# A change to a kernel

A Trainium2 kernel in Tile for eight cores. Each change is traced through the code before it is run; then its result is given, and at the end why.

## The inputs

From the reference program:

~~~python
kernel_name = 'mk_adj_preln_d4_adj_128_52b722'
~~~

The reference program's inputs, by name, type and shape, before any split over the cores:

~~~text
x: bfloat16 [3327, 128]
adj: bfloat16 [3327, 3327]
L0_gnn_Wq: bfloat16 [1024, 128]
L0_gnn_Wk: bfloat16 [1024, 128]
L0_gnn_Wv: bfloat16 [1024, 128]
L0_gnn_Wo: bfloat16 [128, 1024]
L1_gnn_embed: bfloat16 [128, 128]
L1_gnn_layer: bfloat16 [256, 128]
L1_gnn_embed_bias: bfloat16 [128]
L1_gnn_layer_bias: bfloat16 [128]
L2_gnn_weight: bfloat16 [128, 128]
L2_gnn_bias: bfloat16 [128]
L3_gnn_W_in: bfloat16 [128, 128]
L3_gnn_W_out: bfloat16 [128, 128]
~~~

## The kernel

This version passes the check below. Parts that the changes do not touch are left out, as marked.

~~~python
import math
import concourse.bass as bass
from concourse import mybir
from concourse.masks import make_identity
BF = mybir.dt.bfloat16
FP = mybir.dt.float32
A = mybir.AluOpType
F = mybir.ActivationFunctionType
AX = mybir.AxisListType
N = 3327
NB = 416
MT = 26
RL = 448
HS = 16
BLK = [(512 * i, 512) for i in range(6)] + [(3072, 256)]
GT = RL * 128 + 3328
SCALE = 128 ** -0.5
QK_BOUND = 20.0
ADJ_BOUND = 20.0
ROW_BOUND = 10.0
H1 = 1.0 - 34 * 2.0 ** -24
HA = 1.0 - 4 * 2.0 ** -24
LOGS = "natural_log_exp_and_others"
def input_shard_spec():
    return {}
def kernel(tc, ins, outs):
# ... lines 27 to 29 left out
    def pool(name, bufs, **kw):
        cm = tc.tile_pool(name=name, bufs=bufs, **kw)
        return cm, cm.__enter__()
# ... lines 33 to 37 left out
    accs = [psA.tile([128, 512], FP, name=f"acc{i}") for i in range(2)]
    par = [0]
    qpl, kpl = (dram.tile([8, GT], BF, name=n) for n in ("qpl", "kpl"))
    vfl = dram.tile([GT * 8], BF, name="vfl")
    exo = dram.tile([8, 16, 128], FP, name="exo")
    opl = dram.tile([9, 53376], FP, name="opl")
    edr = [dram.tile([8, 128, MT * w // 8], BF, name=f"edr{b}") for b, (_, w) in enumerate(BLK)]
    def S3(dt=FP):
        if dt == FP:
            return psS.tile([128, 3, 512], FP, name="S")
        return psS.tile([128, 3, 1024], BF, name="S")
    def aux(dt=FP):
        t = accs[1 - par[0]]
        return t[:] if dt == FP else t[:].bitcast(BF)
    cur = {}
# ... lines 53 to 59 left out
    ident = const.tile([128, 128], BF, name="ident")
    WoT = const.tile([128, 8, 128], BF, name="WoT")
    xo = const.tile([104, 4, 128], BF, name="xo")
    x1 = const.tile([104, 4, 128], FP, name="x1")
    mhalf = const.tile([128, 4], FP, name="mhalf")
    att_cm, att = pool("att", 1)
    V_sb = att.tile([128, HS, MT, 9], BF, name="V_sb")
# ... lines 67 to 72 left out
    def eprep_load(b, eng=nc.sync):
        n0, w = BLK[b]
        r = w // 8
        an = esp.tile([64, 3328], BF, name="an52", bufs=1)
# ... lines 77 to 85 left out
    def eprep_part(b, t0, t1):
        r = BLK[b][1] // 8
        st = {}
        def tr(i0, i1):
            if i0 == t0:
                st["ps"] = aux(BF)
                if t0 == 0:
                    mine[b] = esp.tile([128, MT, r], BF, name="mine")
            av = an52[b][:].rearrange("n (p t) -> n t p", t=MT)
            for i in range(i0, i1):
                nc.tensor.transpose(st["ps"][:, r * (i - t0):r * (i - t0) + r], av[:r, i, :], ident[:r, :r])
        def ex():
            nc.scalar.activation(mine[b][:, t0:t1, :].rearrange("p t n -> p (t n)"), st["ps"][:, :(t1 - t0) * r], F.Exp, scale=2.0)
        return [lambda i=i: tr(i, min(i + 3, t1)) for i in range(t0, t1, 3)] + [ex]
    def bcast(parts):
        with tc.collective(replica_groups=[list(range(8))], shared_outs=[p[0] for p in parts], sems=len(parts)) as cc:
            for p, recv in zip(parts, cc.sems):
                inc = cc.remote_dma_broadcast_einops(p[1], p[2], remote_sem=recv, repeat=p[3])
                cc.wait_inc(recv, inc if isinstance(inc, int) else 16, acquire=[p[0]])
    def flat(m):
        return m.rearrange("p t n -> p (t n)")
    def eprep_send(b):
        bcast([(edr[b][:], edr[b][:], flat(mine[b][:]), "R p f -> S R p f")])
    def next_head():
        bcast([(exo[:], exo[:], cur["ob0"][:16, 0:128], "R p f -> S R p f")])
        nc.sync.dma_start(out=opl[:, 53232:53360], in_=exo[bass.ds(nc.s_assert_within(pid + 1 - is7, 0, 7), 1), 0:9, :].rearrange("a h n -> (a h) n"))
    def new_E(b):
        r = BLK[b][1] // 8
        return ebp.tile([128, 8 * MT * 64], BF, name="E")[:, :8 * MT * r].rearrange("p (r t n) -> p r t n", r=8, t=MT)
    def load_E(b):
        E = new_E(b)
        nc.sync.dma_start(out=E.rearrange("p r t n -> p r (t n)"), in_=edr[b][:, :, :].rearrange("r p f -> p r f"))
        return E
    def load_heads(s):
        K = kq.tile([128, 3328], BF, name="K")
        Q = kq.tile([128, 3328], BF, name="Q")
        nc.vector.memset(K[:, 3327:3328], 0.0)
        nc.vector.memset(Q[:, 3327:3328], 0.0)
        Vr = kq.tile([128, 4, MT * 8], BF, name="Vr")
# ... lines 125 to 134 left out
    with tc.tile_pool(name="pro", bufs=1) as pro, tc.tile_pool(name="pro2", bufs=3) as pro2, tc.tile_pool(name="pro3", bufs=6) as pro3:
        xr = pro.tile([112, 4, 128], BF, name="xr")
# ... lines 137 to 139 left out
        for wname in ("L0_gnn_Wk", "L0_gnn_Wq", "L0_gnn_Wv"):
            wn[wname] = pro2.tile([128, 8, 128], BF, name="wn")
# ... lines 142 to 146 left out
        WN = ("L0_gnn_Wk", "L0_gnn_Wq", "L0_gnn_Wv")
# ... lines 148 to 151 left out
        z = pro.tile([128, 256], BF, name="z")
# ... lines 153 to 155 left out
        for wi, wname in enumerate(WN):
            wt = pro.tile([128, 1024], BF, name=wname + "T")
# ... lines 158 to 169 left out
        hT = pro.tile([128, 4, 112], BF, name="hT")
        def make_hT(a0, a1):
            ps = aux(BF)
            for a in range(a0, a1):
                nc.tensor.transpose(ps[:, a * 112:a * 112 + 112], hb[:, a, :], ident[:112, :112])
            nc.vector.tensor_copy(hT[:, a0:a1, :].rearrange("p a r -> p (a r)"), ps[:, 112 * a0:112 * a1])
        make_hT(0, 1)
        E = new_E(0)
        m0 = mine[0]
        bcast([(E[:, :, 0:7, :], E[:, :, 0:7, :].rearrange("p r t n -> p r (t n)"), flat(m0[:, 0:7, :]), "R p f -> S p R f")])
        def store_nat(wi, a, nat):
            r0 = 112 * a if a < 3 else loc3
            if wi < 2:
                dst = (kpl, qpl)[wi]
                nc.sync.dma_start(out=dst[:, bass.ds(r0 * 128, 112 * 128)].rearrange("h (r w) -> r h w", w=128), in_=nat[:].rearrange("p (h w) -> p h w", h=8))
            else:
                nc.sync.dma_start(out=vfl[bass.ds(r0 * 1024, 112 * 1024)].rearrange("(r f) -> r f", f=1024), in_=nat[:])
        for wi, wname in enumerate(WN):
# ... lines 188 to 190 left out
            nat = pro3.tile([112, 1024], BF, name="nat")
# ... lines 192 to 195 left out
            store_nat(wi, 0, nat)
        layernorm_relu(nc, pro, xr[:], 112, "p1", mhalf, range(1, 4), hb)
        par[0] = 0
        make_hT(1, 4)
# ... lines 200 to 207 left out
        KQ = load_heads(0)
        natq = {}
        def project_steps(a):
            steps = []
            for wi, wname in enumerate(WN):
                for hf in range(2):
                    def mm(wi=wi, wname=wname, hf=hf):
                        p = aux()
                        if hf == 0:
                            natq[wi] = pro3.tile([112, 1024], BF, name="nat")
                        nc.tensor.matmul(p[:112, :], hT[:, a, :], wT[wname][:, 512 * hf:512 * hf + 512], start=True, stop=True)
                        nc.vector.tensor_copy(natq[wi][:, 512 * hf:512 * hf + 512], p[:112, :])
                        if hf == 1:
                            store_nat(wi, a, natq[wi])
                    steps.append([mm, lambda: None, lambda: None])
            return steps
        def zero_tails():
            for dst in (qpl, kpl):
                nc.sync.dma_start(out=dst[:, 416 * 128:].rearrange("h (p f) -> p h f", p=29), in_=z[:29, None, :].broadcast_to([29, 8, 256]))
            for i in range(2):
                nc.sync.dma_start(out=vfl[416 * 1024 + i * 29696:416 * 1024 + (i + 1) * 29696].rearrange("(p f) -> p f", f=256), in_=z[:116, :])
        nblk = len(BLK)
        blocks = [(s, b) for s in range(4) for b in range(nblk)]
        cur.update({"E": {}, "KQ": {}, "fill": [], "batch": []})
        def put_ob(rows, w, stores):
            ob = obp.tile([128, 512], FP, name="ob")
            nc.vector.tensor_copy(ob[:rows, :w], accs[par[0]][:rows, :w])
            for dst, src in stores:
                cur["dma"] = nc.sync.dma_start(out=dst, in_=ob[src])
            return ob
        def block_groups(k):
            s, b = blocks[k]
            n0, w = BLK[b]
            r = w // 8
            acc = accs[k % 2]
            tw_ = 512 // w
            units = [(tp, h) for tp in range(MT // tw_) for h in range(4)]
            G = (len(units) + 2) // 3
            def make(gi):
                grp = units[3 * gi:3 * gi + 3]
                L = len(grp)
                g = {}
                def qk():
                    K, Q = cur["KQ"][s]
                    Kv = K[:].rearrange("e (p t) -> e t p", t=MT)
                    S = g["S"] = S3()
                    for j in range(tw_):
                        for i, (tp, h) in enumerate(grp):
                            nc.tensor.matmul(S[:, i, w * j:w * j + w], Kv[32 * h:32 * h + 8, tw_ * tp + j, :], Q[32 * h:32 * h + 8, n0:n0 + w], start=True, stop=True)
                def soft():
                    E = cur["E"][k]
                    Pg = pb.tile([128, 3, 512], BF, name="Pg")
                    g["act"] = nc.scalar.activation(Pg[:, :L, :], g["S"][:, :L, :], F.Exp, scale=SCALE)
                    Pm = g["P"] = pb.tile([128, 3, 512], BF, name="Pm")
                    a = 0
                    while a < L:
                        tp = grp[a][0]
                        e = a
                        while e < L and grp[e][0] == tp:
                            e += 1
                        for j in range(tw_):
                            nc.vector.tensor_tensor(
                                Pm[:, a:e, w * j:w * j + w].rearrange("p k (r n) -> p k r n", n=r), Pg[:, a:e, w * j:w * j + w].rearrange("p k (r n) -> p k r n", n=r),
                                E[:, None, :, tw_ * tp + j, :].broadcast_to([128, e - a, 8, r]), A.mult)
                        a = e
                def pv():
                    for j in range(tw_):
                        for i, (tp, h) in enumerate(grp):
                            t = tw_ * tp + j
                            nc.tensor.matmul(acc[32 * h:32 * h + 9, :w], V_sb[:, 4 * s + h, t, :], g["P"][:, i, w * j:w * j + w], start=(t == 0), stop=(t == MT - 1), tile_position=(0, 32 * h))
                    if gi == G - 1:
                        nn = min(w, N - n0)
                        ob = put_ob(128, w, [(opl[:, 3327 * (4 * s + h) + n0:3327 * (4 * s + h) + n0 + nn], (slice(32 * h, 32 * h + 9), slice(0, nn))) for h in range(4)])
                        if k == 0:
                            cur["ob0"] = ob
                g.update(qk=qk, soft=soft, pv=pv, k=k, left=G - 1 - gi, first=gi == 0)
                return g
            return [make(gi) for gi in range(G)]
        def run_fill(left):
            batch = cur["batch"]
            if not batch and cur["fill"]:
                if callable(cur["fill"][0]):
                    cur["fill"].pop(0)()
                    return
                if len(cur["fill"][0]) <= left:
                    batch = cur["batch"] = list(cur["fill"].pop(0))
            if batch:
                batch.pop(0)()
        def begin_block(k):
            if k >= nblk - 1 and k + 1 < len(blocks):
                cur["E"][k + 1] = load_E(blocks[k + 1][1])
        pend = []
        def run_blocks(ks, fills, drain):
            def do_pv():
                g = pend.pop(0)
                par[0] = g["k"] % 2
                if g["first"]:
                    assert not cur["batch"], g["k"]
                    cur["fill"][:0] = fills(g["k"])
                g["pv"]()
                run_fill(g["left"])
            for k in ks:
                groups = block_groups(k)
                begin_block(k)
                for g in groups:
                    g["qk"]()
                    g["soft"]()
                    if k == 0 and g["first"]:
                        after_first(g["act"])
                    cur["act"] = g.get("act")
                    pend.append(g)
# ... lines 319 to 323 left out
        NOP = [lambda: None]
        def store_E(b):
            nc.sync.dma_start(out=edr[b][:, :, :].rearrange("r p f -> p r f"), in_=cur["E"][b].rearrange("p r t n -> p r (t n)"))
        def send_direct(b):
            E = cur["E"][b]
            bcast([(E, E.rearrange("p r t n -> p r (t n)"), flat(mine[b][:]), "R p f -> S p R f")])
# ... lines 330 to 332 left out
        def fetch(b):
            cur["E"][b] = load_E(b)
        def after_first(inst):
            with tc.issue_after(inst.ins):
                late_part[-1]()
            E = cur["E"][0][:, :, 7:26, :]
            bcast([(E, E.rearrange("p r t n -> p r (t n)"), flat(m0[:, 7:26, :]), "R p f -> S p R f")])
        def epr(b):
            return [eprep_part(b, 0, 13) + NOP * 2, eprep_part(b, 13, 26) + NOP]
        def make_table(b, first=False):
            h0, h1 = epr(b)
            return [h0, h1] + ([lambda: send_direct(b)] if b == 1 else [lambda: eprep_send(b)]) + ([lambda: eprep_load(b + 1)] if b + 1 < nblk else []) + ([lambda: fetch(b)] if b > 1 else [])
# ... lines 345 to 348 left out
        def fills0(k):
            return side if k == 0 else [next_head] if k == 1 else []
# ... lines 351 to 355 left out
    adjT = late.tile([104, 32, NB], BF, name="adjT")
    adjc = late.tile([104, 32, NB], BF, name="adjc")
    ans = {}
    def own_rows(a):
        an = late.tile([128, 3584], BF, name="an")
        nc.vector.memset(an[:104, 3327:3328], 0.0)
        if a < 3:
            nc.sync.dma_start(out=an[:104, :N], in_=adj[bass.ds(pid * 416 + 104 * a, 104), :])
        else:
            nc.sync.dma_start(out=an[:103, :N], in_=adj[bass.ds(pid * 416 + 312, 103), :])
            nc.sync.dma_start(out=an[103:104, :N], in_=adj[bass.ds(lastrow, 1), :])
        ans[a] = an
    def adjT_piece(a, q):
        st = {}
        def tr(i):
            if i == 0:
                st["ps"] = aux(BF)
            nc.tensor.transpose(st["ps"][:104, 104 * i:104 * i + 104], ans[a][:104, (q + i) * 104:(q + i) * 104 + 104], ident[:104, :104])
            if i == 7:
                nc.vector.tensor_copy(adjT[:, q:q + 8, 104 * a:104 * a + 104], st["ps"][:104, :832].rearrange("p (q n) -> p q n", q=8))
        return [lambda i=i: tr(i) for i in range(8)]
    def load_adjc():
        nc.gpsimd.memset(adjc[:, 31, :], 0.0)
        fl = ins["adj"][:, :].flatten()
        win = fl[bass.ds(pid * 416, 3326 * N)].rearrange("(m q) -> m q", q=N)
        nc.sync.dma_start(out=adjc[:, 0:31, :], in_=win[0:3224, 0:416].rearrange("(q p) n -> p q n", p=104))
        nc.sync.dma_start(out=adjc[:102, 31, :], in_=win[3224:3326, 0:416])
        nc.sync.dma_start(out=adjc[102:103, 31, 0:415], in_=fl[bass.ds(pid * 416 + 3326 * N, 415)][None, :])
    def load_wo():
        wo = late.tile([128, 128, 8], BF, name="wo", tag="wo")
        nc.sync.dma_start(out=wo[:], in_=ins["L0_gnn_Wo"][:, :].rearrange("o (w h) -> o w h", h=8))
        for a in range(3):
            nc.sync.dma_start(out=xo[:, a, :], in_=x[bass.ds(pid * 416 + 104 * a, 104), :])
        nc.sync.dma_start(out=xo[:103, 3, :], in_=x[bass.ds(pid * 416 + 312, 103), :])
        nc.sync.dma_start(out=xo[103:104, 3, :], in_=x[bass.ds(lastrow, 1), :])
        wobox[0] = wo
    wobox = [None]
    def wo_steps():
        st = {}
        def tr(h):
            if h == 0:
                st["ps"] = aux(BF)
            nc.tensor.transpose(st["ps"][:, h * 128:h * 128 + 128], wobox[0][:, :, h], ident[:])
            if h == 7:
                nc.vector.tensor_copy(WoT[:].rearrange("p h w -> p (h w)"), st["ps"])
        return [lambda h=h: tr(h) for h in range(8)]
    lost = {}
    def l0_read(a):
        on = late.tile([104, 9, 128], FP, name="on", tag="on")
        nc.sync.dma_start(out=on[:], in_=opl[:, bass.ds(pid * 16 + 104 * a * 128, 104 * 128)].rearrange("h (p w) -> p h w", w=128))
        rden = late.tile([104, 128], FP, name="rden")
        nc.vector.reciprocal(rden[:], on[:, 8, :])
        nn = late.tile([104, 8, 128], BF, name="nn")
        nc.vector.tensor_tensor(nn[:], on[:, 0:8, :], rden[:, None, :].broadcast_to([104, 8, 128]), A.mult)
        lost[a] = nn
    def l0_steps(a):
        st = {}
        def tr(h):
            if h == 0:
                st["ps"] = aux(BF)
            nc.tensor.transpose(st["ps"][:, 104 * h:104 * h + 104], lost[a][:, h, :], ident[:104, :104])
            if h == 7:
                st["OT"] = late.tile([128, 8, 104], BF, name="OT")
                nc.vector.tensor_copy(st["OT"][:].rearrange("p h r -> p (h r)"), st["ps"][:, :832])
        def mm(h):
            if h == 0:
                st["ps"] = aux()
            nc.tensor.matmul(st["ps"][:104, :128], st["OT"][:, h, :], WoT[:, h, :], start=(h == 0), stop=(h == 7))
            if h == 7:
                nc.vector.tensor_tensor(x1[:, a, :], xo[:, a, :], st["ps"][:104, :128], A.add)
        return [lambda h=h: tr(h) for h in range(8)] + [lambda h=h: mm(h) for h in range(8)]
    stats = late.tile([128, 4], BF, name="stats")
    nc.vector.memset(stats[:, 0:3], 0.0)
    nc.vector.memset(stats[:, 3:4], -1e30)
    rowmax = late.tile([104, 4], BF, name="rowmax")
    foldb = {}
    def new_fold():
        foldb[0] = late.tile([128, 2304], BF, name="fold", tag="on")
    planes = {}
    def fold_steps(P, src, w, dst):
        def halve(i):
            if i == 0:
                new_fold()
            fold = foldb[0]
            n = w >> (i + 1)
            a = src()[:P, 0:n] if i == 0 else fold[:P, 0:n]
            b = src()[:P, n:2 * n] if i == 0 else fold[:P, n:2 * n]
            if i == 0:
                bits = src()[:P, 0:w].bitcast(mybir.dt.int16)
                nc.vector.tensor_scalar(bits, bits, 0x7FFF, None, A.bitwise_and)
            nc.vector.tensor_tensor(fold[:P, 0:n], a, b, A.max)
        def last():
            nc.vector.tensor_reduce(dst, foldb[0][:P, 0:w >> 3], axis=AX.X, op=A.max)
        return [[lambda i=i: halve(i) for i in range(3)] + [last]]
    def row_steps(a):
        st = {}
        def first():
            new_fold()
            nc.vector.tensor_tensor(foldb[0][:104, 0:1664], ans[a][:104, 0:1664], ans[a][:104, 1663:3327], A.max)
        def halve(n):
            fold = foldb[0]
            nc.vector.tensor_tensor(fold[:104, 0:n], fold[:104, 0:n], fold[:104, n:2 * n], A.max)
        def last():
            nc.vector.tensor_reduce(rowmax[:, a:a + 1], foldb[0][:104, 0:208], axis=AX.X, op=A.max)
        return [[first, lambda: halve(832), lambda: halve(416), lambda: halve(208), last]]
    def load_plane(i):
        t = planes[i] = late.tile([128, 3584], BF, name="an")
        nc.sync.dma_start(out=t[:], in_=(qpl, kpl)[i][:, 0:RL * 128].rearrange("h (p f) -> h p f", p=16))
    stat8 = late.tile([128, 8, 4], BF, name="stat8")
    smax = late.tile([128, 4], BF, name="smax")
    sone = late.tile([1, 4], FP, name="sone")
    cmp = late.tile([1, 4], FP, name="cmp")
    flag = late.tile([1, 1], mybir.dt.int32, name="flag")
    def stat_local():
        nc.vector.tensor_reduce(stats[:104, 2:3], rowmax[:], axis=AX.X, op=A.max)
        nrow = late.tile([104, 4], BF, name="nrow")
        nc.vector.tensor_scalar(nrow[:], rowmax[:], -1.0, None, A.mult)
        nc.vector.tensor_reduce(stats[:104, 3:4], nrow[:], axis=AX.X, op=A.max)
    def stat_gather():
        bcast([(stat8[:], stat8[:], stats[:], "R p f -> S p R f")])
        nc.vector.tensor_reduce(smax[:], stat8[:].rearrange("p r c -> p c r"), axis=AX.X, op=A.max)
    def stat_flag():
        ps = aux(BF)
        for c in range(4):
            nc.tensor.transpose(ps[0:1, 128 * c:128 * c + 128], smax[:, c:c + 1], ident[:])
        nc.vector.tensor_reduce(sone[:], ps[0:1, 0:512].rearrange("p (c m) -> p c m", c=4), axis=AX.X, op=A.max)
        nc.vector.tensor_tensor(cmp[:, 0:1], sone[:, 0:1], sone[:, 1:2], A.mult)
        nc.vector.tensor_scalar(cmp[:, 0:1], cmp[:, 0:1], 8.0 * SCALE, QK_BOUND, A.mult, A.is_gt)
        nc.vector.tensor_scalar(cmp[:, 1:2], sone[:, 2:3], ADJ_BOUND, None, A.is_gt)
        nc.vector.tensor_scalar(cmp[:, 2:3], sone[:, 3:4], ROW_BOUND, None, A.is_gt)
        nc.vector.tensor_reduce(cmp[:, 3:4], cmp[:, 0:3], axis=AX.X, op=A.add)
        nc.vector.tensor_copy(flag[:], cmp[:, 3:4])
    tw = Tail(tc, ins, const)
    tw.mh = mhalf
    ones = late.tile([104, 1], BF, name="ones")
    nc.vector.memset(ones[:], 1.0)
    degs = [late.tile([104, 4], FP, name=f"deg{i}") for i in range(2)]
    def deg_steps(i, a):
        st = {}
        def mm(q0):
            if q0 == 0:
                st["ps"] = aux()
            for q in range(q0, q0 + 4):
                nc.tensor.matmul(st["ps"][:104, 0:1], (adjT, adjc)[i][:, q, 104 * a:104 * a + 104], ones[:], start=(q == 0), stop=(q == 31))
            if q0 == 28:
                nc.vector.tensor_copy(degs[i][:, a:a + 1], st["ps"][:104, 0:1])
        return [lambda q=q: mm(q) for q in range(0, 32, 4)] + NOP
    def deg_finish():
        tw.res = []
        for deg in degs:
            mk = tw.ts(deg, 0.0, None, A.is_gt)
            dg = tw.tt(tw.tt(deg, mk), tw.ts(mk, -1.0, 1.0, A.mult, A.add), A.add)
            tw.res.append(tw.rec(dg))
# ... lines 509 to 516 left out
    def later(fn):
        def go():
            with tc.issue_after(cur["dma"].ins):
                fn()
        return go
# ... lines 522 to 545 left out
    with tc.If(unsafe > 0):
        with tc.tile_pool(name="slow", bufs=1) as sp:
            def slow_tile(o, n0, K8, V1, dst):
                q8 = sp.tile([8, 128], BF, name="q8")
                nc.sync.dma_start(out=q8[:], in_=qpl[:, bass.ds(nc.s_assert_within(o + n0, 0, RL * 128), 128)])
                ad = sp.tile([128, 3328], BF, name="ad")
                nc.sync.dma_start(out=ad[:, :N], in_=adj[bass.ds(n0, 128), :])
                lg = sp.tile([128, 3328], FP, name="lg")
                for c0 in range(0, 7, 3):
                    S = S3()
# ... lines 556 to 561 left out
                mx = sp.tile([128, 1], FP, name="mx")
                nc.vector.tensor_reduce(mx[:], lg[:, :N], axis=AX.X, op=A.max)
                nc.vector.tensor_scalar(mx[:], mx[:], -2.0, None, A.mult)
                P = sp.tile([128, 3328], BF, name="P")
                nc.vector.memset(P[:, N:], 0.0)
                nc.scalar.activation(P[:, :N], lg[:, :N], F.Exp, bias=mx[:, 0:1], scale=2.0)
                PT = sp.tile([128, MT, 128], BF, name="PT")
# ... lines 569 to 576 left out
                ob = sp.tile([16, 128], FP, name="ob")
                nc.vector.tensor_copy(ob[:9, :], accs[0][:9, :128])
                nc.sync.dma_start(out=dst, in_=ob[:9, :])
            def slow_kv(o):
                K8 = sp.tile([8, 3328], BF, name="K8")
                nc.sync.dma_start(out=K8[:, :N], in_=kpl[:, bass.ds(o, N)])
                Vn = sp.tile([128, MT, 8], BF, name="Vn")
                nc.sync.dma_start(out=Vn[:], in_=vfl[bass.ds(o * 8, 3328 * 8)].rearrange("(t p e) -> p t e", p=128, e=8))
                V1 = sp.tile([128, MT, 9], BF, name="V1")
                nc.vector.memset(V1[:, :, 8:9], 1.0)
                nc.vector.tensor_copy(V1[:, :, 0:8], Vn[:])
                return K8, V1
            with tc.For_i(0, 16) as j:
                o = nc.s_assert_within(off0 + j * 3327, 0, 112 + 15 * 3327)
                K8, V1 = slow_kv(o)
                with tc.For_i(0, MT) as t:
                    n0 = nc.s_assert_within(t * 128 - ((t + 7) >> 5), 0, 3199)
                    slow_tile(o, n0, K8, V1, opl[:, bass.ds(nc.s_assert_within(j * 3327 + n0, 0, 53104), 128)])
            o = off0 + 16 * 3327
            K8, V1 = slow_kv(o)
            slow_tile(o, 0, K8, V1, opl[:, 16 * 3327:16 * 3327 + 128])
            for a in range(3):
                l0_read(a)
                for fn in l0_steps(a):
                    fn()
    def l0_tail():
        on = late.tile([104, 9, 128], FP, name="on", tag="on")
        src = opl[:, bass.ds(pid * 16 + 312 * 128, 104 * 128)].rearrange("h (p w) -> p h w", w=128)
        nc.sync.dma_start(out=on[:, 4:9, :], in_=src[:, 4:9, :])
        nc.scalar.dma_start(out=on[:, 0:4, :], in_=src[:, 0:4, :])
        nn = late.tile([104, 8, 128], BF, name="nn")
        OT = late.tile([128, 8, 104], BF, name="OT")
        S = S3()
        rden = late.tile([104, 128], FP, name="rden")
        nc.scalar.activation(rden[:], on[:, 8, :], F.Ln)
        nc.scalar.activation(rden[:], rden[:], F.Exp, scale=-1.0)
        for i in (1, 0):
            nc.vector.tensor_tensor(nn[:, 4 * i:4 * i + 4, :], on[:, 4 * i:4 * i + 4, :], rden[:, None, :].broadcast_to([104, 4, 128]), A.mult)
            ps = accs[i][:].bitcast(BF)
            for h in range(4):
                nc.tensor.transpose(ps[:, 104 * h:104 * h + 104], nn[:, 4 * i + h, :], ident[:104, :104])
            dst = OT[:, 4 * i:4 * i + 4, :].rearrange("p h r -> p (h r)")
            if i:
                nc.scalar.copy(dst, ps[:, :416])
            else:
                nc.vector.tensor_copy(dst, ps[:, :416])
            for h in range(4 * i, 4 * i + 4):
                nc.tensor.matmul(S[:104, 0, :128], OT[:, h, :], WoT[:, h, :], start=(h == 4), stop=(h == 3))
        nc.vector.tensor_tensor(x1[:, 3, :], xo[:, 3, :], S[:104, 0, :128], A.add)
    tw.run(out, S3, accs, ident, mhalf, x1, adjT, adjc, l0_tail)
    for cm in (late_cm, psA_cm, psS_cm, const_cm, dram_cm):
        cm.__exit__(None, None, None)
def layernorm_relu(nc, pool, xin, P, tag, mhalf, sel=range(4), h=None):
    a0, a1 = sel[0], sel[-1] + 1
    st = pool.tile([P, 4, 6], FP, name=tag + "st")
    ag = pool.tile([P, 4, 2], FP, name=tag + "ag")
    for a in sel:
        nc.vector.bn_stats(st[:, a, :], xin[:, a, :])
    for a in sel:
        nc.vector.bn_aggr(ag[:, a, :], st[:, a:a + 1, :])
    ve = pool.tile([P, 4], FP, name=tag + "ve")
    nc.vector.tensor_scalar(ve[:, a0:a1], ag[:, a0:a1, 1], 1e-5, None, A.add)
    rstd = pool.tile([P, 4], FP, name=tag + "rstd")
    nc.gpsimd.tensor_tensor(rstd[:, a0:a1], ve[:, a0:a1], mhalf[:P, a0:a1], A.pow)
    y = pool.tile([P, 4, 128], FP, name=tag + "y")
    for a in sel:
        nc.vector.tensor_scalar(y[:, a, :], xin[:, a, :], ag[:, a, 0:1], rstd[:, a:a + 1], A.subtract, A.mult)
    if h is None:
        h = pool.tile([P, 4, 128], BF, name=tag + "h")
    nc.vector.tensor_scalar(h[:, a0:a1, :], y[:, a0:a1, :], 0.0, None, A.max)
    return h
class Tail:
    P = 104
    MN = 1.0 - 0.004
    def __init__(self, tc, ins, const):
        self.tc, self.nc, self.ins, self.const = tc, tc.nc, ins, const
        self.pool = const
        self.uid = 0
    def sm(self):
        self.uid += 1
        return self.pool.tile([self.P, 4], FP, name=f"s_{self.uid}")
    def big(self, n, d=FP, w=128):
        self.uid += 1
        return self.pool.tile([self.P, 4, w], d, name=f"{n}_{self.uid}", tag=f"big_{n}")
    def ts(self, a, s1, s2, o0, o1=None):
        r = self.sm()
        if o1 is None:
            self.nc.vector.tensor_scalar(r[:], a[:], s1, None, o0)
        else:
            self.nc.vector.tensor_scalar(r[:], a[:], s1, s2, o0, o1)
        return r
    def tt(self, a, b, o=A.mult):
        r = self.sm()
        self.nc.vector.tensor_tensor(r[:], a[:], b[:], o)
        return r
    def stt(self, a, s, b, o0, o1):
        r = self.sm()
        self.nc.vector.scalar_tensor_tensor(r[:], a[:], s, b, o0, o1)
        return r
    def rec(self, a):
        r = self.sm()
        self.nc.vector.reciprocal(r[:], a[:])
        return r
    def bc(self, s):
        return s[:, :, None].broadcast_to([self.P, 4, 128])
    def b4(self, b):
        return b[:self.P, None, :].broadcast_to([self.P, 4, 128])
    def y4(self, y):
        return y[:self.P, 0:1].broadcast_to([self.P, 4])
    def rnorm(self, ss, floor):
        c = self.ts(ss, floor, None, A.max)
        r = self.sm()
        self.nc.gpsimd.tensor_tensor(r[:], c[:], self.mh[:self.P, :], A.pow)
        return r, self.tt(c, r)
    def act(self, v, f, **kw):
        r = self.sm()
        self.last = self.nc.scalar.activation(r[:], v[:], f, **kw)
        return r
    def preload_tanh(self, after):
        d = self.sm()
        self.nc.scalar.activation(d[:, 0:1], after[:self.P, 3:4], F.Tanh, bias=1.0, scale=0.0)
    def preload_logs(self):
        with self.tc.issue_after(self.last.ins):
            self.nc.scalar.preload_act_table_set(LOGS)
    SMALL = 1e-6
    def artanh2(self, c, cc, om):
        lc = self.act(c, F.Ln)
        lcc = self.act(cc, F.Ln)
        m = self.act(om, F.Ln)
        self.last_m = self.last
        n = self.act(lcc, F.Exp, scale=0.5)
        r = self.act(lc, F.Exp, scale=-0.5)
        p = self.act(n, F.Ln, bias=1.0)
        return self.stt(p, 2.0, m[:], A.mult, A.subtract), r
    def artanh2_sq(self, ss, hi2):
        c = self.ts(ss, self.SMALL, None, A.max)
        cc = self.ts(ss, self.SMALL, hi2, A.max, A.min)
        om = self.ts(cc, -1.0, 1.0, A.mult, A.add)
        l, r = self.artanh2(c, cc, om)
        return self.stt(l, 0.5, r[:], A.mult, A.mult)
    def artanh2_om(self, om, hi2):
        cr = self.ts(om, -1.0, 1.0, A.mult, A.add)
        omc = self.ts(om, 1.0 - hi2, 1.0 - self.SMALL, A.max, A.min)
        c = self.ts(cr, self.SMALL, None, A.max)
        cc = self.ts(cr, self.SMALL, hi2, A.max, A.min)
        l, r = self.artanh2(c, cc, omc)
        return self.stt(l, 0.5, r[:], A.mult, A.mult)
    def hyper(self, o, ss, mul, b1, eps, top=None):
        y2, omy = b1
        with self.tc.issue_after(self.last.ins), self.tc.issue_after(self.last_m.ins):
            self.preload_tanh(ss)
        r, n = self.rnorm(ss, 1e-30)
        db = self.sm()
        self.nc.vector.tensor_tensor(db[:], o[:, :, 128], o[:, :, 129], A.add)
        th = self.act(self.tt(mul, n), F.Tanh)
        self.preload_logs()
        if top is not None:
            th = self.ts(th, top, None, A.min)
        gm = self.tt(th, r)
        x2 = self.tt(th, th)
        t = self.stt(gm, 2.0, db[:], A.mult, A.mult)
        d = self.stt(x2, y2[:self.P, 0:1], t[:], A.mult, A.add)
        rd = self.rec(self.ts(d, 1.0, eps, A.add, A.max))
        cB = self.ts(x2, -1.0, 1.0, A.mult, A.add)
        cA = self.stt(t, 1.0, self.y4(y2), A.add, A.add)
        k = self.tt(cA, gm)
        c2 = self.tt(cB, rd)
        om = self.ts(c2, omy[:self.P, 0:1], None, A.mult)
        c1 = self.tt(k, rd)
        return c1, c2, om
    def layernorm_relu(self, x, h, sel=range(4)):
        nc, P = self.nc, self.P
        self.uid += 1
        a0, a1 = sel[0], sel[-1] + 1
        st = self.pool.tile([P, 4, 6], FP, name=f"lnst{self.uid}")
        ag = self.pool.tile([P, 4, 2], FP, name=f"lnag{self.uid}")
        rl = self.big(f"lnrl{len(sel)}")
        for a in sel:
            nc.vector.bn_stats(st[:, a, :], x[:, a, :])
        for a in sel:
            nc.vector.bn_aggr(ag[:, a, :], st[:, a:a + 1, :])
        lv = self.sm()
        rstd = self.sm()
        nc.scalar.activation(lv[:, a0:a1], ag[:, a0:a1, 1], F.Ln, bias=self.eps5[:P, 0:1])
        nc.scalar.activation(rstd[:, a0:a1], lv[:, a0:a1], F.Exp, scale=-0.5)
        for a in sorted(sel, key=lambda a: (a % 2, a)):
            nc.vector.tensor_scalar(rl[:, a, :], x[:, a, :], ag[:, a, 0:1], 0.0, A.subtract, A.max)
        for a in sel:
            if a < 2:
                nc.vector.tensor_scalar(h[:, a, :], rl[:, a, :], rstd[:, a:a + 1], None, A.mult)
            else:
                nc.scalar.mul(h[:, a, :], rl[:, a, :], rstd[:, a:a + 1])
    def sumsq(self, a, r=None, sel=range(4)):
        r = self.sm() if r is None else r
        w = self.big("sqw")
        for i in sel:
            self.nc.scalar.activation(w[:, i, :], a[:, i, 0:128], F.Square, accum_out=r[:, i:i + 1])
        return r
    def lincomb(self, dst, o, c1, b, c2, plus=None):
        nc, P = self.nc, self.P
        t2 = self.big("lc2")
        if plus is None:
            nc.vector.tensor_tensor(t2[:], self.b4(b), self.bc(c2), A.mult)
            for a in range(4):
                nc.vector.scalar_tensor_tensor(dst[:, a, :], o[:, a, 0:128], c1[:, a:a + 1], t2[:, a, :], A.mult, A.add)
            return
        for a in range(4):
            nc.scalar.mul(t2[:, a, :], b[:P, :], c2[:, a:a + 1])
        t3 = self.big("lc3")
        for a in range(4):
            nc.vector.scalar_tensor_tensor(t3[:, a, :], o[:, a, 0:128], c1[:, a:a + 1], plus[:, a, :], A.mult, A.add)
        for a in (0, 2):
            nc.vector.tensor_tensor(dst[:, a:a + 2, :], t2[:, a:a + 2, :], t3[:, a:a + 2, :], A.add)
    def load_weights(self):
        nc, const, P = self.nc, self.const, self.P
        def load_w(name, rows):
            t = const.tile([128, rows // 128, 128], BF, name=name + "sb")
            nc.sync.dma_start(out=t[:], in_=self.ins[name][:, :].rearrange("(a p) d -> p a d", p=128))
            return t
        self.emb = load_w("L1_gnn_embed", 128)
        self.lay = load_w("L1_gnn_layer", 256)
        self.w3i = load_w("L3_gnn_W_in", 128)
        self.w3o = load_w("L3_gnn_W_out", 128)
        self.w2n = load_w("L2_gnn_weight", 128)
        self.b16 = {}
        for name in ("L1_gnn_embed_bias", "L1_gnn_layer_bias", "L2_gnn_bias"):
            self.b16[name] = const.tile([128, 128], BF, name=name + "b16")
            nc.sync.dma_start(out=self.b16[name][:], in_=self.ins[name][None, :].broadcast_to([128, 128]))
    def weights(self, aux, ident, mhalf):
        nc, const, P = self.nc, self.const, self.P
        self.mh = mhalf
        self.pool = const
        self.ones1 = const.tile([128, 1], BF, name="ones1")
        nc.vector.memset(self.ones1[:], 1.0)
        self.eps5 = const.tile([128, 1], FP, name="eps5")
        nc.vector.memset(self.eps5[:], 1e-5)
        self.w2T = const.tile([128, 130], BF, name="w2T")
# ... lines 814 to 816 left out
        self.rows = {}
    def bias_row(self, name):
        b = self.const.tile([128, 128], FP, name=name + "b")
        self.nc.vector.tensor_copy(b[:], self.b16[name][:])
        self.rows[name] = b, self.sq_row(b, name)
    def with_dot(self, w, b, name, dst=None):
        nc = self.nc
        if dst is None:
            dst = self.const.tile([128, 130], BF, name=name)
            nc.vector.tensor_copy(dst[:, 0:128], w)
        t = self.const.tile([128, 128], FP, name="sqrow")
        nc.vector.tensor_tensor(t[:], w, b, A.mult)
        d = self.const.tile([128, 1], FP, name=name + "d")
        nc.vector.tensor_reduce(d[:], t[:], axis=AX.X, op=A.add)
        nc.vector.tensor_copy(dst[:, 128:129], d[:])
        nc.vector.tensor_tensor(dst[:, 129:130], d[:], dst[:, 128:129], A.subtract)
        return dst
    def weight_steps(self, aux, ident, mhalf):
        def layer(i):
            self.layd = self.layd + [self.with_dot(self.lay[:, i, :], self.rows["L1_gnn_layer_bias"][0][:], f"layd{i}")]
        def embed():
            self.layd = []
            self.embd = self.with_dot(self.emb[:, 0, :], self.rows["L1_gnn_embed_bias"][0][:], "embd")
            self.be, self.be1 = self.rows["L1_gnn_embed_bias"]
            self.bl, self.bl1 = self.rows["L1_gnn_layer_bias"]
        return ([lambda: self.weights(aux, ident, mhalf)] + [lambda name=name: self.bias_row(name) for name in ("L1_gnn_embed_bias", "L1_gnn_layer_bias", "L2_gnn_bias")]
                + [embed, lambda: layer(0), lambda: layer(1)])
    def hyper_bias(self):
        nc, tp = self.nc, self.pool
        b2, (b22, _) = self.rows["L2_gnn_bias"]
        c, r, n, bs = (tp.tile([128, 1], FP, name="hyb" + k) for k in "crnb")
        nc.vector.tensor_scalar(c[:], b22[:], 1e-30, None, A.max)
# ... lines 849 to 852 left out
        self.hb = tp.tile([128, 128], FP, name="hb")
# ... lines 854 to 856 left out
    def sq_row(self, b, name):
        w = self.const.tile([128, 128], FP, name="sqrow")
        self.nc.vector.tensor_tensor(w[:], b[:], b[:], A.mult)
        y2 = self.const.tile([128, 1], FP, name=name + "y2")
        self.nc.vector.tensor_reduce(y2[:], w[:], axis=AX.X, op=A.add)
        omy = self.const.tile([128, 1], FP, name=name + "om")
        self.nc.vector.tensor_scalar(omy[:], y2[:], -1.0, 1.0, A.mult, A.add)
        return y2, omy
    def run(self, out, S3, accs, ident, mhalf, x1, adjT, adjc, l0_tail):
        with self.tc.tile_pool(name="tail", bufs=1, reuse_waits="tile") as tp:
            self.pool = tp
            self.run_(out, S3, accs, ident, mhalf, x1, adjT, adjc, l0_tail, tp)
    def run_(self, out, S3, accs, ident, mhalf, x1, adjT, adjc, l0_tail, tp):
        nc, tc, P = self.nc, self.tc, self.P
        tt, ts, stt, rec, bc = self.tt, self.ts, self.stt, self.rec, self.bc
        def sl(o, a):
            return o[:P, a // 2, 130 * (a % 2):130 * (a % 2) + 130]
        def transpose4(src, t, sel=range(4)):
            S = S3(BF)
            for half in range(2):
# ... lines 877 to 879 left out
                for c in cs:
                    nc.tensor.transpose(S[:, half, 104 * c:104 * c + 104], src[:, 2 * half + c, :], ident[:P, :P])
                dst = t[:, 2 * half + cs[0]:2 * half + cs[-1] + 1, :].rearrange("p a r -> p (a r)")
                ps = S[:, half, 104 * cs[0]:104 * cs[-1] + 104]
                if half:
                    nc.scalar.copy(dst, ps)
                else:
                    nc.vector.tensor_copy(dst, ps)
        def project(hT, w, f, sel=range(4)):
            S = S3()
            for a in sel:
                nc.tensor.matmul(sl(S, a), hT[:, a, :], w[:], start=True, stop=True)
            for half in range(2):
                c = [a for a in sel if a // 2 == half]
                if not c:
                    continue
                ps = S[:P, half, 130 * (c[0] % 2):130 * (c[-1] % 2) + 130].rearrange("p (c d) -> p c d", d=130)
                if half:
                    nc.scalar.copy(f[:, c[0]:c[-1] + 1, :], ps)
                else:
                    nc.vector.tensor_copy(f[:, c[0]:c[-1] + 1, :], ps)
        def hid(name):
            return tp.tile([P, 4, 128], BF, name=name), tp.tile([128, 4, 104], BF, name=name + "T")
        def gather(mine, name):
            every = tp.tile([P, 8, 512], BF, name="every" + name)
            with tc.collective(replica_groups=[list(range(8))], shared_outs=[every[:]], sems=1) as cc:
                (recv,) = cc.sems
                cc.remote_dma_broadcast_einops(every[:], mine[:].rearrange("p a d -> p (a d)"), remote_sem=recv, repeat="R p f -> S p R f")
                cc.wait_inc(recv, 16, acquire=[every[:]])
            return every
        def adj_mul(every, lhs, S=None):
            ps = (S3() if S is None else S)[:, 0, :NB]
            for q in range(32):
                nc.tensor.matmul(ps, every[:, q // 4, (q % 4) * 128:(q % 4) * 128 + 128], lhs[:, q, :], start=(q == 0), stop=(q == 31))
            return ps
        def col_sums(sqs):
            ps = accs[1][:P, 0:4 * len(sqs)]
            for i, sq in enumerate(sqs):
                for a in range(4):
                    nc.tensor.matmul(ps[:, 4 * i + a:4 * i + a + 1], sq[:, 104 * a:104 * a + 104], self.ones1[:], start=True, stop=True)
            return ps
        res = self.res
        h0, h0T = hid("h0")
        of = self.big("of", w=130)
        ss0, sso = self.sm(), self.sm()
        for sel in (range(3), range(3, 4)):
            self.layernorm_relu(x1, h0, sel)
            transpose4(h0, h0T, sel)
            self.sumsq(h0, ss0, sel)
            project(h0T, self.embd, of, sel)
            self.sumsq(of, sso, sel)
            if sel[0] == 0:
                l0_tail()
        mul = self.artanh2_sq(ss0, H1)
        c1, c2, om = self.hyper(of, sso, mul, self.be1, 1e-7)
        a2 = self.artanh2_om(om, H1)
        hh = self.big("hh")
        self.lincomb(hh, of, c1, self.be, c2)
        t1 = self.big("t1", BF)
        last = nc.vector.tensor_tensor(t1[:], hh[:], bc(a2), A.mult)
        ev = gather(t1, "1")
        with tc.issue_after(last.ins), tc.issue_after(self.last.ins):
            self.preload_tanh(a2)
            self.hyper_bias()
            o1 = self.big("o1", w=130)
            project(h0T, self.layd[0], o1)
        su = adj_mul(ev, adjT)
        sq = tp.tile([128, NB], BF, name="sq0")
        nc.scalar.square(sq[:], su)
        uT = tp.tile([128, NB], BF, name="uTb")
        nc.vector.tensor_copy(uT[:], su)
        ss3 = col_sums([sq])
        o2 = S3()
        for a in range(4):
            nc.tensor.matmul(sl(o2, a), uT[:, 104 * a:104 * a + 104], self.layd[1][:], start=True, stop=True)
        r3, n3 = self.rnorm(ss3, 1e-14)
        th3 = self.act(n3, F.Tanh)
        self.preload_logs()
        g3 = tt(th3, r3)
        mul = self.artanh2_sq(tt(ss0, tt(th3, th3), A.add), H1)
        oc = self.big("oc", w=130)
        for a in range(4):
            nc.vector.scalar_tensor_tensor(oc[:, a, :], sl(o2, a), g3[:, a:a + 1], o1[:, a, :], A.mult, A.add)
        c1, c2, _ = self.hyper(oc, self.sumsq(oc), mul, self.bl1, 1e-7)
        x2 = tp.tile([P, 4, 128], FP, name="x2")
        self.lincomb(x2, oc, c1, self.bl, c2, x1)
        h2, h2T = hid("h2")
        self.layernorm_relu(x2, h2)
# ... lines 968 to 970 left out
        project(h2T, self.w2T, of)
        mul = self.artanh2_sq(ssx, HA)
        c1, c2, om = self.hyper(of, self.sumsq(of), mul, self.hb1, 1e-15, self.MN)
        a2 = self.artanh2_om(om, self.MN * self.MN)
        hh = self.big("hh")
        self.lincomb(hh, of, c1, self.hb, c2)
        t2 = self.big("t1", BF)
        nc.vector.tensor_tensor(t2[:], hh[:], bc(a2), A.mult)
        ev = gather(t2, "2")
        su = adj_mul(ev, adjT)
        sq = tp.tile([128, NB], BF, name="sq0")
        nc.scalar.square(sq[:], su)
        ruT = tp.tile([128, NB], BF, name="uTb")
        nc.vector.tensor_scalar(ruT[:], su, 0.0, None, A.max)
        sqr = tp.tile([128, NB], BF, name="sq1")
        nc.vector.tensor_tensor(sqr[:], ruT[:], ruT[:], A.mult)
        ss = col_sums([sq, sqr])
        c = tp.tile([P, 8], FP, name="cl2")
        nc.vector.tensor_scalar(c[:], ss, 1e-30, None, A.max)
        lg = tp.tile([P, 8], FP, name="lg2")
        nc.scalar.activation(lg[:], c[:], F.Ln)
        r = tp.tile([P, 8], FP, name="r2")
        nc.scalar.activation(r[:], lg[:], F.Exp, scale=-0.5)
        self.preload_tanh(r)
        n = tp.tile([P, 8], FP, name="n2")
        nc.vector.tensor_tensor(n[:], c[:], r[:], A.mult)
        cu = stt(n[:, 0:4], math.atanh(self.MN), r[:, 0:4], A.min, A.mult)
        thr = self.act(tt(cu, n[:, 4:8]), F.Tanh)
        self.preload_logs()
        kc = stt(thr, self.MN, r[:, 4:8], A.min, A.mult)
        ps = accs[0][:].bitcast(BF)
        for a in range(4):
            nc.tensor.transpose(ps[:P, 128 * a:128 * a + 128], ruT[:, 104 * a:104 * a + 104], ident[:])
        x3 = tp.tile([P, 4, 128], FP, name="x3")
        for a in range(4):
            nc.vector.scalar_tensor_tensor(x3[:, a, :], ps[:P, 128 * a:128 * a + 128], kc[:, a:a + 1], x2[:, a, :], A.mult, A.add)
        h3 = tp.tile([P, 4, 128], BF, name="h3")
        self.layernorm_relu(x3, h3)
        ev = gather(h3, "3")
        Ss = [S3(), S3()]
        sums = [adj_mul(ev, lhs, S) for lhs, S in ((adjT, Ss[0]), (adjc, Ss[1]))]
        xf = x3
        for i, (w, rd) in enumerate(((self.w3i, res[0]), (self.w3o, res[1]))):
            uT = tp.tile([128, NB], BF, name=f"uT{i}")
            nc.vector.tensor_copy(uT[:, 0:208], sums[i][:, 0:208])
            nc.scalar.copy(uT[:, 208:416], sums[i][:, 208:416])
            xn_ = tp.tile([P, 4, 128], FP if i == 0 else BF, name=f"xf{i}")
            for a in range(4):
                o = Ss[i][:P, 1 + a, 0:128] if a < 2 else accs[a - 2][:P, 0:128]
                nc.tensor.matmul(o, uT[:, 104 * a:104 * a + 104], w[:, 0, :], start=True, stop=True)
                nc.vector.scalar_tensor_tensor(xn_[:, a, :], o, rd[:, a:a + 1], xf[:, a, :], A.mult, A.add)
            xf = xn_
        ev = gather(xf, "4")
        e4 = ev[:].rearrange("p r (a d) -> p (r a) d", a=4)
        nc.sync.dma_start(out=out[0:1664, :].rearrange("(g p) d -> p g d", p=104), in_=e4[:, 0:16, :])
        nc.scalar.dma_start(out=out[1664:3224, :].rearrange("(g p) d -> p g d", p=104), in_=e4[:, 16:31, :])
        nc.sync.dma_start(out=out[3224:3327, :], in_=e4[:103, 31, :])
~~~

## The check

Each version is built for the chip and then run in the instruction-level simulator with its race detector on. The run must end, and the outputs must be finite and agree with the reference within bounds. A version can fail by a data race, a semaphore race, a deadlock, NaN or inf, wrong values, a read of memory that it has not written, or a refusal by the build. The simulator fills memory that was never written with NaN and refuses most reads of bytes that still belong to an earlier tile. Tile gives a tile its slot at its first write; tiles of one tag take their slots in the order in which the code first writes them, while other ready work may be reordered; a deadlock over slots is found when the kernel is built. The race detector takes semaphore waits and drains, with what follows from them, as order. Queue order serves between TensorE's matmuls and transposes, except in the row-tile case below; on another engine it does not order a compute instruction's write after an earlier compute instruction's read, whatever the distance. It also counts as data races, when nothing orders them, two engines on one PSUM bank and 32-partition quadrant, reads included; two matmuls from different row tiles of one tiling mode into one bank and quadrant; and two Pool instructions in which different Q7 cores both read or both write the same 16 partitions, the cores being counted from each operand's start partition. A wait on an engine's compute instruction covers its earlier compute instructions. Most reads of SBUF or PSUM bytes last written under another tensor's name are refused, padding included.

## Change 1, to the kernel above

~~~diff
--- before.py
+++ after.py
@@ -229,11 +229,15 @@
         nblk = len(BLK)
         blocks = [(s, b) for s in range(4) for b in range(nblk)]
         cur.update({"E": {}, "KQ": {}, "fill": [], "batch": []})
-        def put_ob(rows, w, stores):
+        def put_ob(rows, w, stores, last=False):
             ob = obp.tile([128, 512], FP, name="ob")
             nc.vector.tensor_copy(ob[:rows, :w], accs[par[0]][:rows, :w])
-            for dst, src in stores:
-                cur["dma"] = nc.sync.dma_start(out=dst, in_=ob[src])
+            for i, (dst, src) in enumerate(stores):
+                if last and i % 2:
+                    with tc.issue_after(cur["act"].ins):
+                        nc.scalar.dma_start(out=dst, in_=ob[src])
+                else:
+                    cur["dma"] = nc.sync.dma_start(out=dst, in_=ob[src])
             return ob
         def block_groups(k):
             s, b = blocks[k]
@@ -277,7 +281,7 @@
                             nc.tensor.matmul(acc[32 * h:32 * h + 9, :w], V_sb[:, 4 * s + h, t, :], g["P"][:, i, w * j:w * j + w], start=(t == 0), stop=(t == MT - 1), tile_position=(0, 32 * h))
                     if gi == G - 1:
                         nn = min(w, N - n0)
-                        ob = put_ob(128, w, [(opl[:, 3327 * (4 * s + h) + n0:3327 * (4 * s + h) + n0 + nn], (slice(32 * h, 32 * h + 9), slice(0, nn))) for h in range(4)])
+                        ob = put_ob(128, w, [(opl[:, 3327 * (4 * s + h) + n0:3327 * (4 * s + h) + n0 + nn], (slice(32 * h, 32 * h + 9), slice(0, nn))) for h in range(4)], k == len(blocks) - 1)
                         if k == 0:
                             cur["ob0"] = ob
                 g.update(qk=qk, soft=soft, pv=pv, k=k, left=G - 1 - gi, first=gi == 0)
@@ -623,7 +627,7 @@
             for h in range(4 * i, 4 * i + 4):
                 nc.tensor.matmul(S[:104, 0, :128], OT[:, h, :], WoT[:, h, :], start=(h == 4), stop=(h == 3))
         nc.vector.tensor_tensor(x1[:, 3, :], xo[:, 3, :], S[:104, 0, :128], A.add)
-    tw.run(out, S3, accs, ident, mhalf, x1, adjT, adjc, l0_tail)
+    tw.run(out, S3, accs, ident, mhalf, x1, adjT, adjc, l0_tail, WoT[:, 0:4, :])
     for cm in (late_cm, psA_cm, psS_cm, const_cm, dram_cm):
         cm.__exit__(None, None, None)
 def layernorm_relu(nc, pool, xin, P, tag, mhalf, sel=range(4), h=None):
@@ -862,11 +866,11 @@
         omy = self.const.tile([128, 1], FP, name=name + "om")
         self.nc.vector.tensor_scalar(omy[:], y2[:], -1.0, 1.0, A.mult, A.add)
         return y2, omy
-    def run(self, out, S3, accs, ident, mhalf, x1, adjT, adjc, l0_tail):
+    def run(self, out, S3, accs, ident, mhalf, x1, adjT, adjc, l0_tail, busy):
         with self.tc.tile_pool(name="tail", bufs=1, reuse_waits="tile") as tp:
             self.pool = tp
-            self.run_(out, S3, accs, ident, mhalf, x1, adjT, adjc, l0_tail, tp)
-    def run_(self, out, S3, accs, ident, mhalf, x1, adjT, adjc, l0_tail, tp):
+            self.run_(out, S3, accs, ident, mhalf, x1, adjT, adjc, l0_tail, busy, tp)
+    def run_(self, out, S3, accs, ident, mhalf, x1, adjT, adjc, l0_tail, busy, tp):
         nc, tc, P = self.nc, self.tc, self.P
         tt, ts, stt, rec, bc = self.tt, self.ts, self.stt, self.rec, self.bc
         def sl(o, a):
@@ -907,9 +911,15 @@
                 cc.remote_dma_broadcast_einops(every[:], mine[:].rearrange("p a d -> p (a d)"), remote_sem=recv, repeat="R p f -> S p R f")
                 cc.wait_inc(recv, 16, acquire=[every[:]])
             return every
-        def adj_mul(every, lhs, S=None):
+        def warm_up(after):
+            t = tp.tile([128, 32], BF, name="warm", bufs=3)
+            nc.vector.memset(t[:], 0.0)
+            nc.vector.tensor_copy(t[:P, 0:4], after[:, 0:4])
+            for _ in range(16):
+                nc.tensor.matmul(accs[1][:32, :], t[:], busy[:], start=True, stop=True)
+        def adj_mul(every, lhs, S=None, qs=range(32)):
             ps = (S3() if S is None else S)[:, 0, :NB]
-            for q in range(32):
+            for q in qs:
                 nc.tensor.matmul(ps, every[:, q // 4, (q % 4) * 128:(q % 4) * 128 + 128], lhs[:, q, :], start=(q == 0), stop=(q == 31))
             return ps
         def col_sums(sqs):
@@ -932,6 +942,7 @@
                 l0_tail()
         mul = self.artanh2_sq(ss0, H1)
         c1, c2, om = self.hyper(of, sso, mul, self.be1, 1e-7)
+        warm_up(c1)
         a2 = self.artanh2_om(om, H1)
         hh = self.big("hh")
         self.lincomb(hh, of, c1, self.be, c2)
@@ -971,6 +982,7 @@
         project(h2T, self.w2T, of)
         mul = self.artanh2_sq(ssx, HA)
         c1, c2, om = self.hyper(of, self.sumsq(of), mul, self.hb1, 1e-15, self.MN)
+        warm_up(c1)
         a2 = self.artanh2_om(om, self.MN * self.MN)
         hh = self.big("hh")
         self.lincomb(hh, of, c1, self.hb, c2)
@@ -1001,6 +1013,7 @@
         ps = accs[0][:].bitcast(BF)
         for a in range(4):
             nc.tensor.transpose(ps[:P, 128 * a:128 * a + 128], ruT[:, 104 * a:104 * a + 104], ident[:])
+        warm_up(kc)
         x3 = tp.tile([P, 4, 128], FP, name="x3")
         for a in range(4):
             nc.vector.scalar_tensor_tensor(x3[:, a, :], ps[:P, 128 * a:128 * a + 128], kc[:, a:a + 1], x2[:, a, :], A.mult, A.add)
@@ -1008,19 +1021,22 @@
         self.layernorm_relu(x3, h3)
         ev = gather(h3, "3")
         Ss = [S3(), S3()]
-        sums = [adj_mul(ev, lhs, S) for lhs, S in ((adjT, Ss[0]), (adjc, Ss[1]))]
-        xf = x3
-        for i, (w, rd) in enumerate(((self.w3i, res[0]), (self.w3o, res[1]))):
+        xf = [x3, tp.tile([P, 4, 128], FP, name="xf0"), tp.tile([P, 4, 128], BF, name="xf1")]
+        def message(i, w, rd):
             uT = tp.tile([128, NB], BF, name=f"uT{i}")
-            nc.vector.tensor_copy(uT[:, 0:208], sums[i][:, 0:208])
-            nc.scalar.copy(uT[:, 208:416], sums[i][:, 208:416])
-            xn_ = tp.tile([P, 4, 128], FP if i == 0 else BF, name=f"xf{i}")
+            nc.vector.tensor_copy(uT[:, 0:208], Ss[i][:, 0, 0:208])
+            nc.scalar.copy(uT[:, 208:416], Ss[i][:, 0, 208:416])
+            if i == 0:
+                adj_mul(ev, adjc, Ss[1], range(16))
             for a in range(4):
                 o = Ss[i][:P, 1 + a, 0:128] if a < 2 else accs[a - 2][:P, 0:128]
                 nc.tensor.matmul(o, uT[:, 104 * a:104 * a + 104], w[:, 0, :], start=True, stop=True)
-                nc.vector.scalar_tensor_tensor(xn_[:, a, :], o, rd[:, a:a + 1], xf[:, a, :], A.mult, A.add)
-            xf = xn_
-        ev = gather(xf, "4")
+                nc.vector.scalar_tensor_tensor(xf[i + 1][:, a, :], o, rd[:, a:a + 1], xf[i][:, a, :], A.mult, A.add)
+        adj_mul(ev, adjT, Ss[0])
+        message(0, self.w3i, res[0])
+        adj_mul(ev, adjc, Ss[1], range(16, 32))
+        message(1, self.w3o, res[1])
+        ev = gather(xf[2], "4")
         e4 = ev[:].rearrange("p r (a d) -> p (r a) d", a=4)
         nc.sync.dma_start(out=out[0:1664, :].rearrange("(g p) d -> p g d", p=104), in_=e4[:, 0:16, :])
         nc.scalar.dma_start(out=out[1664:3224, :].rearrange("(g p) d -> p g d", p=104), in_=e4[:, 16:31, :])
~~~

### Trace

1. Hunks, in order.
 - `put_ob`: gains `last`. Odd-indexed stores of `ob` go out on the scalar queue under `issue_after(cur["act"].ins)`. Touches `ob`, DRAM `opl` and `cur["dma"]`.
 - `pv`: passes `k == len(blocks) - 1`.
 - `tw.run`, `run`, `run_`: a new argument `busy = WoT[:, 0:4, :]`.
 - `warm_up`: new tile tag "warm" [128, 32] BF with bufs=3, a memset, a copy, and 16 matmuls into `accs[1][:32, :]`. `adj_mul` gains `qs`.
 - Three calls: `warm_up(c1)`, `warm_up(c1)`, `warm_up(kc)`.
 - Last layer: `sums` goes away. `message` splits the adjc accumulation into q 0..15 and 16..31 around the layer-0 output matmuls. `xf` becomes a list of three tiles.

2. `put_ob` indices. There are 6 blocks per s and 4 values of s, so `blocks` has 24 entries and only k=23 (s=3, b=5) passes True. There w=256, n0=3072 and nn=min(256, 255)=255. Stores i=0,2 go on sync with heads 12 and 14; i=1,3 go on scalar with heads 13 and 15. Sources are `ob[32h:32h+9, 0:255]`, written by `tensor_copy(ob[:rows, :w], ...)` with rows=128. Accumulator rows between the heads were copied before too, so no new byte is read. Does another caller break? The default `last=False` gives the old path. The shapes and the destination columns 3327*(12+h)+3072 are unchanged.

3. Is `cur["act"]` defined, and can the order edge close a cycle? `run_blocks` prints `cur["act"] = g.get("act")` after `g["soft"]()` and before `pend.append(g)`. At the final pv it is therefore the exp of a group already issued. The edge says: the scalar DMA comes after that exp. The DMA needs the `ob` copy, which needs the last pv matmul, which needs `Pm`, which needs the last exp. All arrows point from exp to DMA; no exp depends on these stores. No cycle.

4. Do later users of `opl` or `ob` rely on the sync queue alone? `later` anchors on `cur["dma"]`, a real instruction on sync. That edge is only an issue-order edge. The Trainium skill says completion is not FIFO per issuing engine, so data safety has to come from the semaphore. `l0_read`, `l0_tail` and the slow path read `opl` as a tracked tile, so each read waits on every overlapping store, scalar ones included. The release of `ob` depends on all its accessors. The two queues carry plain copies to disjoint heads. Closed.

5. `warm_up` operands. Stationary `t[:]` is [128, 32] BF, moving `busy[:]` is [128, 4, 128] BF, so K=128 on both and M=32. The moving operand has 4*128=512 contiguous columns. The output `accs[1][:32, :]` is [32, 512] FP, 2048 bytes, one whole bank. Both inputs are bf16. The moving limit of 512 is met exactly. Would the 3-D moving shape against a 2-D output be refused? The element counts agree (512 and 512), and a multi-dim access pattern is a legal operand; no printed line compares ranks. A small risk remains here.

6. Who writes the bytes read? `t`: the memset covers [128, 32], then the copy covers [:104, 0:4] from `after[:, 0:4]`, a [104, 4] FP tile from `sm()`. Rows 104..127 are zero by the memset. `WoT`: `wo_steps` copies the full 1024 columns from `st["ps"]` at h==7, and `l0_tail`, issued before the first `warm_up`, already reads it. It sits in `const`, which is closed only after `tw.run`. No NaN source: the products are finite, and nobody reads them anyway.

7. Slots of "warm": three calls, bufs=3, so each has its own slot and no release is needed. Growth is 3*64=192 bytes per partition, too small to make a sum worthwhile; the total cannot be formed from the printed lines. The memset and the copy are both on the vector engine and overlap in [:104, 0:4]; the tracked WAW between them gets its wait.

8. `accs[1]` across the first call. Earlier use: `l0_tail` with i=1 transposes into `accs[1]`, and `nc.scalar.copy(dst, ps[:, :416])` reads it. The warm matmul is a tracked write of the same tile, so it waits for that read. The next use is `col_sums([sq])`, which writes `accs[1][:104, 0:4]` with start=True and is then read by vector. Each start=True matmul overwrites its own columns, so leftovers from the warm matmuls do not add in. TensorE order: the warm matmuls have K=128 from partition 0 and `col_sums` has K=128 from partition 0, so both use row tile 0; queue order serves.

9. Second call: `rnorm(ss3, ...)` was the vector reader of the former sums, again a tracked access before the new write. Then `col_sums([sq, sqr])` overwrites columns 0..7, and `c` reads them. Could the warm writes, still draining, spoil these sums? MATMULs start and complete in program order by the skill's account, and the vector read waits on the last sum matmul.

10. Third call: `warm_up(kc)` comes after transposes into `accs[0]`, while vector then reads `accs[0]` for `x3`. The warm matmuls write `accs[1]`, a different bank, so there is no conflict. The previous reader of `accs[1]` is the `c` clamp, which `kc` itself depends on. The next user is `message(0)`, a=3, writing `accs[1][:104, 0:128]` with start=True.

11. Split accumulation. Trips: `adj_mul(ev, adjT, Ss[0])` runs q=0..31. In `message(0)` the uT0 copies read `Ss[0]` plane 0; then adjc q=0..15 runs with start only at q=0 and no stop. Then four matmuls with start=True go to `Ss[0]` planes 1 and 2, `accs[0]` and `accs[1]`. Then q=16..31 runs without start, with stop at 31. Does a start in between clear the open group's bits? A zero region is one 2 KiB bank. The open group is in `Ss[1]` plane 0. Planes are 512 FP = 2048 bytes, so each plane is its own bank, and none of the four targets is that bank. Bits survive and q=16 adds. The middle trip q=16 uses every[:, 4, 0:128] and lhs[:, 16, :], as before.

12. S slots. The code writes `Ss[0]` first and `Ss[1]` second, the same order as the allocation. No other S3 call lies between, so no slot cycle arises. Neither was read before its writes: `Ss[i][:, 0, 0:208]` is inside the [128, 416] just accumulated, and `message(1)` runs after q=31. The vector and scalar halves of one bank in the uT copies are serialised by Tile's bank tracking.

13. `message` outputs. i=0: `xf[1]` FP gets o*res[0]+x3. i=1: `xf[2]` BF gets o*res[1]+xf[1]. The dtypes match the old `xf0`/`xf1`. Matmul i=1 into `accs[0]` waits for the i=0 vector read. `gather(xf[2], "4")` sends BF into the BF `every4`. Values are those of the old order, with per-bank sums unchanged.

14. Left out: parts of `run_blocks`, `transpose4`, `hyper_bias` and `weights`. The printed lines do not need them for the changed accesses.

15. Forecast: a pass. The riskiest new access is the interrupted adjc group, closed by `start=(q == 0)` together with its private bank in `Ss[1][:, 0]`; next is the 3-D `busy` operand, whose 512 columns match the output. No fault was reached on any schedule.

Verdict before the run: it passes the check (chance of passing: 85 in 100).

### Result

The version passed the check.

## Why change 1 passed

A near version produced NaN or inf:

~~~text
concourse.bass_interp.WorkerFailure: Worker process crashed during simulation: 1 (exit code 1), 2 (exit code 1), 3 (exit code 1), 4 (exit code 1), 5 (exit code 1), 6 (exit code 1), 7 (exit code 1), 8 (exit code 1)
Worker 1 raised bass_rust.NonfiniteError: acc0_113 has 3 nan elements, 0.022536057692307692%
(The other workers' errors are in this exception's `raised`, and on stderr.)
~~~

From that version to this one:

~~~diff
--- before.py
+++ after.py
@@ -917,5 +917,5 @@
             nc.vector.tensor_copy(t[:P, 0:4], after[:, 0:4])
             for _ in range(16):
-                nc.tensor.matmul(accs[0][:32, :], t[:], busy[:], start=True, stop=True)
+                nc.tensor.matmul(accs[1][:32, :], t[:], busy[:], start=True, stop=True)
         def adj_mul(every, lhs, S=None, qs=range(32)):
             ps = (S3() if S is None else S)[:, 0, :NB]
~~~

The likeliest break was the third call. `warm_up(kc)` stands between the four transposes into `ps = accs[0][:].bitcast(BF)` and the `x3` lines that read `ps[:P, 128 * a:128 * a + 128]`. The warm matmul is [32, 512] FP, a full 2048-byte bank on partitions 0 to 31, and `start=True` overwrites there. `accs[1][:32, :]` keeps it off those transposes.

The near version wrote `accs[0][:32, :]`. All its accesses were tracked and ordered, so no race arose: the matmuls landed after the transposes and before the reads. Rows 0 to 31 of `ruT`'s transpose were then FP words read as bf16, and some halves decode as NaN. The message fits: 3 elements at 0.022536% make 13312 = 104 × 128, one `ps` slice of `acc0`. The `accs[0]` read in `message` has that size too, but a `start=True` matmul has just written all of it, so the `x3` read is the likely one.

`accs[1]` holds nothing live at the three calls: `l0_tail`'s copy, `rnorm`'s clamp and the `c` clamp have the earlier values, and later `start=True` matmuls rewrite what `col_sums` and `message` read. The deciding rule comes from the code: program order preserves a dependency, not a value overwritten before its reader.

On a chip. No chip run of this version is shown, and a pass in the simulator leaves that open.

The trace in hindsight. Step 10 decided it: it placed `warm_up(kc)` after the transposes into `accs[0]` and before `x3`, and closed on the other bank. It called this only "no conflict"; the near run shows the harm would have been overwritten data. Step 15 ranked other accesses as riskiest.

Step 2 miscounts the blocks: `BLK` has 6 + 1 = 7 entries, so `blocks` has 28, and only k=27 (s=3, b=6) passes True, not k=23 with b=5. Its w=256, n0=3072, nn=255 and heads 12 to 15 are right, so its conclusion holds.

Step 3 is false in "no exp depends on these stores": `l0_tail` runs `F.Exp` on values loaded from `opl`, columns 39936 + 16·pid onward, which reach head 13's store at 46323. The exp named by the edge comes earlier, so the acyclic conclusion stands.

The pass settles the 3-D `busy` operand of step 5, which rested on a guess, and the split adjc group of step 11 in the simulator.

To carry over. When dummy matmuls are added to keep TensorE busy, list for each call which PSUM tile still holds a result awaiting its reader; ordering by Tile does not save a value that the dummy write replaces first.
